# DLRM tower: overlapping the lookup phase and each tile's tail with the next tile's feature transposes, folding the two dense weight blocks, and splitting the start-up loads

A Trainium2 kernel in raw Bass, reviewed for correctness before it was run.

## The reference

~~~python
import numpy as np
import jax
import jax.numpy as jnp
def _softmax(x, axis=-1):
    return jax.nn.softmax(x, axis=axis)
def _gelu(x):
    return jax.nn.gelu(x, approximate=True)
def _silu(x):
    return jax.nn.silu(x)
def _sigmoid(x):
    return jax.nn.sigmoid(x)
def _layernorm(x, axis=-1, eps=1e-05):
    m = jnp.mean(x, axis=axis, keepdims=True)
    v = jnp.var(x, axis=axis, keepdims=True)
    return (x - m) / jnp.sqrt(v + eps)
def _scatter_add(tgt, idx, src, axis=0):
    return tgt.at[idx].add(src)
def _segment_sum(src, seg, n):
    return jax.ops.segment_sum(src, seg, n)
kernel_name = 'mk_dlrm_tower_d1_rec_r8_5e0371'
def setup_inputs(seed: int=0):
    np.random.seed(seed)
    _w = jnp.asarray
    def _rec_inputs():
        import jax
        import jax.numpy as jnp
        _tk = jax.random.key(seed)
        ids = jnp.stack([jax.random.randint(jax.random.fold_in(_tk, 200 + f), (512,), 0, v, jnp.int32) for f, v in enumerate([1000, 125000, 1250, 1250, 12500, 1250, 12500, 1250, 12500, 12500, 1000, 1000, 1250, 12500, 1250, 12500, 1000, 1250, 1000, 12500, 12500, 1250, 1250, 1000, 1250, 1000])], axis=1)
        tbl_0 = 0.05 * jax.random.normal(jax.random.fold_in(_tk, 500 + 0), (1000, 128), jnp.float32)
        tbl_1 = 0.05 * jax.random.normal(jax.random.fold_in(_tk, 500 + 1), (125000, 128), jnp.float32)
        tbl_2 = 0.05 * jax.random.normal(jax.random.fold_in(_tk, 500 + 2), (1250, 128), jnp.float32)
        tbl_3 = 0.05 * jax.random.normal(jax.random.fold_in(_tk, 500 + 3), (1250, 128), jnp.float32)
        tbl_4 = 0.05 * jax.random.normal(jax.random.fold_in(_tk, 500 + 4), (12500, 128), jnp.float32)
        tbl_5 = 0.05 * jax.random.normal(jax.random.fold_in(_tk, 500 + 5), (1250, 128), jnp.float32)
        tbl_6 = 0.05 * jax.random.normal(jax.random.fold_in(_tk, 500 + 6), (12500, 128), jnp.float32)
        tbl_7 = 0.05 * jax.random.normal(jax.random.fold_in(_tk, 500 + 7), (1250, 128), jnp.float32)
        tbl_8 = 0.05 * jax.random.normal(jax.random.fold_in(_tk, 500 + 8), (12500, 128), jnp.float32)
        tbl_9 = 0.05 * jax.random.normal(jax.random.fold_in(_tk, 500 + 9), (12500, 128), jnp.float32)
        tbl_10 = 0.05 * jax.random.normal(jax.random.fold_in(_tk, 500 + 10), (1000, 128), jnp.float32)
        tbl_11 = 0.05 * jax.random.normal(jax.random.fold_in(_tk, 500 + 11), (1000, 128), jnp.float32)
        tbl_12 = 0.05 * jax.random.normal(jax.random.fold_in(_tk, 500 + 12), (1250, 128), jnp.float32)
        tbl_13 = 0.05 * jax.random.normal(jax.random.fold_in(_tk, 500 + 13), (12500, 128), jnp.float32)
        tbl_14 = 0.05 * jax.random.normal(jax.random.fold_in(_tk, 500 + 14), (1250, 128), jnp.float32)
        tbl_15 = 0.05 * jax.random.normal(jax.random.fold_in(_tk, 500 + 15), (12500, 128), jnp.float32)
        tbl_16 = 0.05 * jax.random.normal(jax.random.fold_in(_tk, 500 + 16), (1000, 128), jnp.float32)
        tbl_17 = 0.05 * jax.random.normal(jax.random.fold_in(_tk, 500 + 17), (1250, 128), jnp.float32)
        tbl_18 = 0.05 * jax.random.normal(jax.random.fold_in(_tk, 500 + 18), (1000, 128), jnp.float32)
        tbl_19 = 0.05 * jax.random.normal(jax.random.fold_in(_tk, 500 + 19), (12500, 128), jnp.float32)
        tbl_20 = 0.05 * jax.random.normal(jax.random.fold_in(_tk, 500 + 20), (12500, 128), jnp.float32)
        tbl_21 = 0.05 * jax.random.normal(jax.random.fold_in(_tk, 500 + 21), (1250, 128), jnp.float32)
        tbl_22 = 0.05 * jax.random.normal(jax.random.fold_in(_tk, 500 + 22), (1250, 128), jnp.float32)
        tbl_23 = 0.05 * jax.random.normal(jax.random.fold_in(_tk, 500 + 23), (1000, 128), jnp.float32)
        tbl_24 = 0.05 * jax.random.normal(jax.random.fold_in(_tk, 500 + 24), (1250, 128), jnp.float32)
        tbl_25 = 0.05 * jax.random.normal(jax.random.fold_in(_tk, 500 + 25), (1000, 128), jnp.float32)
        _rk = jax.random.fold_in(_tk, 7)
        r_dense_features = -0.000520686 + 1.00062 * jax.random.normal(jax.random.fold_in(_rk, 101), (512, 128), jnp.float32)
        W_top1 = 0.0405887 * jax.random.normal(jax.random.fold_in(_tk, 801), (607, 512), jnp.float32)
        W_top2 = 0.0441942 * jax.random.normal(jax.random.fold_in(_tk, 802), (512, 256), jnp.float32)
        W_top3 = 0.0625 * jax.random.normal(jax.random.fold_in(_tk, 803), (256, 1), jnp.float32)
        b_top1 = jnp.zeros((512,), jnp.float32)
        b_top2 = jnp.zeros((256,), jnp.float32)
        return (r_dense_features, ids, tbl_0, tbl_1, tbl_2, tbl_3, tbl_4, tbl_5, tbl_6, tbl_7, tbl_8, tbl_9, tbl_10, tbl_11, tbl_12, tbl_13, tbl_14, tbl_15, tbl_16, tbl_17, tbl_18, tbl_19, tbl_20, tbl_21, tbl_22, tbl_23, tbl_24, tbl_25, W_top1, b_top1, W_top2, b_top2, W_top3)
    r_dense_features, ids, tbl_0, tbl_1, tbl_2, tbl_3, tbl_4, tbl_5, tbl_6, tbl_7, tbl_8, tbl_9, tbl_10, tbl_11, tbl_12, tbl_13, tbl_14, tbl_15, tbl_16, tbl_17, tbl_18, tbl_19, tbl_20, tbl_21, tbl_22, tbl_23, tbl_24, tbl_25, W_top1, b_top1, W_top2, b_top2, W_top3 = _rec_inputs()
    def _L0_rec_setup():
        import jax, jax.numpy as jnp
        import numpy as np
        NUM_SPARSE = 26
        EMBED_DIM = 128
        BATCH = 2048
        key = jax.random.key(seed)
        k1, k2 = jax.random.split(key)
        dense_features = jax.random.normal(k1, (BATCH, EMBED_DIM), dtype=jnp.float32)
        sparse_features = jax.random.normal(k2, (BATCH, NUM_SPARSE, EMBED_DIM), dtype=jnp.float32)
        return {'dense_features': dense_features, 'sparse_features': sparse_features}
    _L0_rec_all = _L0_rec_setup()
    _L0_rec_in = {k: v for k, v in _L0_rec_all.items() if k in ()}
    del _L0_rec_all
    return {'r_dense_features': r_dense_features, 'ids': ids, 'tbl_0': tbl_0, 'tbl_1': tbl_1, 'tbl_2': tbl_2, 'tbl_3': tbl_3, 'tbl_4': tbl_4, 'tbl_5': tbl_5, 'tbl_6': tbl_6, 'tbl_7': tbl_7, 'tbl_8': tbl_8, 'tbl_9': tbl_9, 'tbl_10': tbl_10, 'tbl_11': tbl_11, 'tbl_12': tbl_12, 'tbl_13': tbl_13, 'tbl_14': tbl_14, 'tbl_15': tbl_15, 'tbl_16': tbl_16, 'tbl_17': tbl_17, 'tbl_18': tbl_18, 'tbl_19': tbl_19, 'tbl_20': tbl_20, 'tbl_21': tbl_21, 'tbl_22': tbl_22, 'tbl_23': tbl_23, 'tbl_24': tbl_24, 'tbl_25': tbl_25, 'W_top1': W_top1, 'b_top1': b_top1, 'W_top2': W_top2, 'b_top2': b_top2, 'W_top3': W_top3}
def reference(r_dense_features, ids, tbl_0, tbl_1, tbl_2, tbl_3, tbl_4, tbl_5, tbl_6, tbl_7, tbl_8, tbl_9, tbl_10, tbl_11, tbl_12, tbl_13, tbl_14, tbl_15, tbl_16, tbl_17, tbl_18, tbl_19, tbl_20, tbl_21, tbl_22, tbl_23, tbl_24, tbl_25, W_top1, b_top1, W_top2, b_top2, W_top3):
    import jax
    import jax.numpy as jnp
    def _L0_rec_ref(dense_features, sparse_features):
        import jax, jax.numpy as jnp
        import numpy as np
        NUM_SPARSE = 26
        EMBED_DIM = 128
        BATCH = 2048
        F = NUM_SPARSE + 1
        combined = jnp.concatenate([dense_features[:, None, :], sparse_features], axis=1)
        interactions = jnp.einsum('bfd,bgd->bfg', combined, combined)
        iu, ju = jnp.triu_indices(F, k=1)
        interactions_flat = interactions[:, iu, ju]
        return jnp.concatenate([dense_features, interactions_flat], axis=1)
    e = jnp.stack([tbl_0[ids[:, 0]], tbl_1[ids[:, 1]], tbl_2[ids[:, 2]], tbl_3[ids[:, 3]], tbl_4[ids[:, 4]], tbl_5[ids[:, 5]], tbl_6[ids[:, 6]], tbl_7[ids[:, 7]], tbl_8[ids[:, 8]], tbl_9[ids[:, 9]], tbl_10[ids[:, 10]], tbl_11[ids[:, 11]], tbl_12[ids[:, 12]], tbl_13[ids[:, 13]], tbl_14[ids[:, 14]], tbl_15[ids[:, 15]], tbl_16[ids[:, 16]], tbl_17[ids[:, 17]], tbl_18[ids[:, 18]], tbl_19[ids[:, 19]], tbl_20[ids[:, 20]], tbl_21[ids[:, 21]], tbl_22[ids[:, 22]], tbl_23[ids[:, 23]], tbl_24[ids[:, 24]], tbl_25[ids[:, 25]]], axis=1)
    z = _L0_rec_ref(r_dense_features, e)
    z = z.reshape(z.shape[0], -1)
    h = jnp.concatenate([z, r_dense_features], axis=1)
    h = jnp.maximum(h @ W_top1 + b_top1, 0.0)
    h = jnp.maximum(h @ W_top2 + b_top2, 0.0)
    y = h @ W_top3
    return y
_drawn_inputs = setup_inputs
def setup_inputs(seed=0):
    import zlib
    import numpy as np
    out = dict(_drawn_inputs(seed))
    spreads = {'b_top1': (0.0, 0.1), 'b_top2': (0.0, 0.1)}
    factors = {}
    for name, (base, spread) in spreads.items():
        noise = np.random.default_rng([zlib.crc32(name.encode()), seed]).standard_normal(out[name].shape)
        drawn = base * np.exp(spread * noise) if base else spread * noise
        out[name] = jnp.asarray(drawn.astype(out[name].dtype))
    for name, factor in factors.items():
        out[name] = (out[name] * factor).astype(out[name].dtype)
    return out
~~~

## The kernel before

This version passed the check below.

~~~python
from contextlib import ExitStack
import concourse.bass as bass
from concourse import mybir
F32 = mybir.dt.float32
F32R = mybir.dt.float32r
I32 = mybir.dt.int32
U32 = mybir.dt.uint32
ALU = mybir.AluOpType
ACT = mybir.ActivationFunctionType
P = 128
N_TABLES = 26
N_FEATURES = N_TABLES + 1
PAD = 32
QUARTERS = 4
JQ = P // QUARTERS
GATHER_GROUP = 4
ONE_HOT_TABLES = [0, 10, 11, 16, 18, 23]
GATHERED_TABLES = [n for n in range(N_TABLES) if n not in ONE_HOT_TABLES]
N_ONE_HOT = len(ONE_HOT_TABLES)
N_GATHERED = len(GATHERED_TABLES)
SLOTS = [0] + [n + 1 for n in ONE_HOT_TABLES] + [n + 1 for n in GATHERED_TABLES]
LANES = 4
BLOCKS = -(-N_FEATURES // LANES)
BLOCK_ROWS = [min(LANES * c + LANES - 1, N_FEATURES - 1) for c in range(BLOCKS)]
BLOCK_AT = [sum(BLOCK_ROWS[:c]) for c in range(BLOCKS)]
PAIR_ROWS = sum(BLOCK_ROWS)
def dlrm_tower(nc, dense, ids_gather, ids_one_hot, tables, w_dense, w_pairs, b1, w2, b2, w3, out):
    batch = dense.shape[0]
    tiles = batch // P
    rows = tables[ONE_HOT_TABLES[0]].shape[0]
    KR = 125
    chunks = rows // KR
    hidden1 = w_dense.shape[2]
    hidden2 = w2.shape[1]
    n1, n2 = hidden1 // P, hidden2 // P
    assert all(tables[n].shape[0] == rows for n in ONE_HOT_TABLES) and rows == KR * chunks
    moved = 1 + N_GATHERED
    groups = [range(a, min(a + GATHER_GROUP, moved)) for a in range(0, moved, GATHER_GROUP)]
    NG = len(groups)
    act_groups = len(range(0, NG, 2))
    dve_groups = NG - act_groups
    HALF = JQ // 2
    def slot(m):
        return 0 if m == 0 else N_ONE_HOT + m
    with ExitStack() as ctx:
        def sb(name, shape, dt=F32):
            return ctx.enter_context(nc.sbuf_tensor(name, shape, dt))
        def psum(name, shape):
            return ctx.enter_context(nc.psum_tensor(name, shape, F32))
        def sem(name):
            return ctx.enter_context(nc.semaphore(name))
        ident = sb("ident", [P, P])
        row_id = sb("row_id", [KR, chunks])
        idx = sb("idx", [P, 2, N_GATHERED], I32)
        ids_all = sb("ids_all", [KR, N_ONE_HOT, batch], I32)
        table = sb("table", [KR, N_ONE_HOT, chunks, P])
        table_hi = [sb(f"table_hi{i}", [KR, chunks, P], F32R) for i in range(2)]
        table_lo = [sb(f"table_lo{i}", [KR, chunks, P], F32R) for i in range(2)]
        one_hot = [sb(f"one_hot{i}", [KR, chunks, batch], F32R) for i in range(2)]
        looked_up = sb("looked_up", [P, N_ONE_HOT, batch])
        e = sb("e", [P, moved, P])
        eT = sb("eT", [P, P, PAD])
        gram = sb("gram", [P, LANES * BLOCKS, JQ])
        pairs_t = sb("pairs_t", [P, QUARTERS, PAIR_ROWS])
        pairs = sb("pairs", [PAIR_ROWS, LANES, P])
        wd = sb("wd", [P, 2, hidden1])
        wp = sb("wp", [PAIR_ROWS, LANES, hidden1])
        w2s = sb("w2s", [P, n1, hidden2])
        w3s = sb("w3s", [P, n2])
        b1s = sb("b1s", [P, n1])
        b2s = sb("b2s", [P, n2])
        h1 = sb("h1", [P, n1, P])
        h2 = sb("h2", [P, n2, P])
        y = sb("y", [1, batch])
        ps_x = [psum(f"ps_x{i}", [P, GATHER_GROUP, P]) for i in range(2)]
        ps_g = [psum(f"ps_g{i}", [P, 512]) for i in range(2)]
        ps_t = [psum(f"ps_t{i}", [P, 4, P]) for i in range(2)]
        ps_h = [psum(f"ps_h{i}", [P, n1 // 2, P]) for i in range(2)]
        ps_z = [ps_g[i][:, 0:2 * P].rearrange("p (q s) -> p q s", q=2) for i in range(2)]
        ps_h2 = [ps_t[i][:, 0, :] for i in range(n2)]
        ps_y = ps_g[1][0:1, 0:P]
        s_idx = [sem(f"s_idx{i}") for i in range(2)]
        s_ids_all = sem("s_ids_all")
        s_table = [sem(f"s_table{i}") for i in range(N_ONE_HOT)]
        s_dense = sem("s_dense")
        s_w = sem("s_w")
        s_gathered = [sem(f"s_gathered{i}") for i in range(NG)]
        s_const = sem("s_const")
        s_hi = sem("s_hi")
        s_lo = sem("s_lo")
        s_one_hot = sem("s_one_hot")
        s_lookup = sem("s_lookup")
        s_looked_up = sem("s_looked_up")
        s_zero = sem("s_zero")
        s_moved = sem("s_moved")
        s_x_act = sem("s_x_act")
        s_x_dve = sem("s_x_dve")
        s_slots = sem("s_slots")
        s_gram = sem("s_gram")
        s_gram_act = sem("s_gram_act")
        s_gram_dve = sem("s_gram_dve")
        s_turn = sem("s_turn")
        s_turn_act = sem("s_turn_act")
        s_turn_dve = sem("s_turn_dve")
        s_pairs = sem("s_pairs")
        s_pairs_act = sem("s_pairs_act")
        s_pairs_dve = sem("s_pairs_dve")
        s_h1 = sem("s_h1")
        s_h1_act = sem("s_h1_act")
        s_h1_dve = sem("s_h1_dve")
        s_h2 = sem("s_h2")
        s_h2_act = sem("s_h2_act")
        s_h2_dve = sem("s_h2_dve")
        s_y = sem("s_y")
        s_y_row = sem("s_y_row")
        s_out = sem("s_out")
        block = ctx.enter_context(nc.Block())
        @block.sync
        def _(sp):
            for t in range(2):
                sp.dma_start(idx[:, t, :], ids_gather[t]).then_inc(s_idx[t], 16)
            sp.dma_start(ids_all[:], ids_one_hot.partition_broadcast(KR)).then_inc(s_ids_all, 16)
            for i, n in enumerate(ONE_HOT_TABLES):
                sp.dma_start(table[:, i], tables[n].rearrange("(p c) d -> p c d", c=chunks)).then_inc(s_table[i], 16)
            sp.dma_start(wd[:], w_dense.rearrange("s p n -> p s n")).then_inc(s_w, 16)
            sp.dma_start(wp[:], w_pairs.rearrange("a p n -> p a n")).then_inc(s_w, 16)
            sp.dma_start(w2s[:], w2.rearrange("(c p) n -> p c n", p=P)).then_inc(s_w, 16)
            sp.dma_start(w3s[:], w3).then_inc(s_w, 16)
            sp.dma_start(b1s[:], b1).then_inc(s_w, 16)
            sp.dma_start(b2s[:], b2).then_inc(s_w, 16)
            for t in range(1, tiles):
                if t + 1 < tiles:
                    for g in range(NG):
                        sp.wait_ge(s_gathered[g], 16 * t * len([m for m in groups[g] if m]))
                    sp.dma_start(idx[:, (t + 1) % 2, :], ids_gather[t + 1]).then_inc(s_idx[(t + 1) % 2], 16)
                sp.wait_ge(s_moved, NG * (t - 1) + 1)
                sp.dma_start(e[:, 0, :], dense[t * P:(t + 1) * P, :]).then_inc(s_dense, 16)
            sp.wait_ge(s_y_row, tiles)
            sp.dma_start(out.rearrange("b o -> o b"), y[:]).then_inc(s_out, 16)
            sp.wait_ge(s_out, 16)
        @block.gpsimd
        def _(pool):
            pool.memset(ident[:], 0.0).then_inc(s_const, 1)
            pool.iota(row_id[:], [[1, chunks]], base=0, channel_multiplier=chunks,
                      allow_small_or_imprecise_dtypes=True).then_inc(s_const, 1)
            pool.wait_ge(s_const, 1)
            pool.affine_select(out=ident[:], in_=ident[:], compare_op=ALU.not_equal, fill=1.0, base=0,
                               pattern=[[-1, P]], channel_multiplier=1).then_inc(s_const, 1)
            for t in range(tiles):
                pool.wait_ge(s_idx[t % 2], 16 * (t // 2 + 1))
                for g, group in enumerate(groups):
                    if t:
                        pool.wait_ge(s_moved, NG * (t - 1) + g + 1)
                    for m in group:
                        if m:
                            pool.indirect_dma_start(
                                e[:, m, :], None, tables[GATHERED_TABLES[m - 1]],
                                bass.IndirectOffsetOnAxis(ap=idx[:, t % 2, m - 1:m].bitcast(U32), axis=0),
                            ).then_inc(s_gathered[g], 16)
        @block.scalar
        def _(act):
            act.dma_start(e[:, 0, :], dense[0:P, :]).then_inc(s_dense, 16)
            for n in range(N_ONE_HOT):
                act.wait_ge(s_table[n], 16)
                if n >= 2:
                    act.wait_ge(s_lookup, n - 1)
                act.activation(table_hi[n % 2][:], table[:, n], ACT.Copy).then_inc(s_hi, 1)
                if n:
                    act.wait_ge(s_lookup, n)
                    act.copy(looked_up[:, n - 1, :], ps_g[(n - 1) % 2][:]).then_inc(s_looked_up, 1)
            act.wait_ge(s_lookup, N_ONE_HOT)
            act.copy(looked_up[:, N_ONE_HOT - 1, :], ps_g[(N_ONE_HOT - 1) % 2][:]).then_inc(s_looked_up, 1)
            act.wait_ge(s_w, 96)
            act.wait_ge(s_zero, 2)
            with act.Fori(0, tiles) as t:
                act.wait_ge(s_gram, 2 * t)
                for i, g in enumerate(range(0, NG, 2)):
                    act.wait_ge(s_moved, NG * t + g + 1)
                    n = len(groups[g])
                    parts = [(0, 0, 1), (slot(1), 1, n)] if g == 0 else [(slot(groups[g][0]), 0, n)]
                    for at, a, b in parts:
                        last = act.copy(eT[:, :, at:at + b - a].rearrange("p s f -> p f s"), ps_x[0][:, a:b, :])
                    last.then_inc(s_x_act, 1)
                act.wait_ge(s_gram, 2 * t + 1)
                act.copy(gram[:, 0:N_FEATURES, 0:HALF].rearrange("p g j -> p j g"),
                         ps_g[0][:, 0:HALF * N_FEATURES].rearrange("p (j g) -> p j g", g=N_FEATURES)).then_inc(s_gram_act, 1)
                act.wait_ge(s_turn, 2 * t + 1)
                for c in range(4):
                    last = act.copy(pairs_t[:, :, BLOCK_AT[c]:BLOCK_AT[c] + BLOCK_ROWS[c]],
                                    ps_t[0][:, c, :].rearrange("p (q f) -> p q f", f=PAD)[:, :, 0:BLOCK_ROWS[c]])
                last.then_inc(s_turn_act, 1)
                act.wait_ge(s_pairs, t + 1)
                for q in range(2):
                    last = act.copy(pairs[:, :, q * JQ:(q + 1) * JQ],
                                    ps_z[0][0:PAIR_ROWS, q, :].rearrange("p (a j) -> p a j", j=JQ))
                last.then_inc(s_pairs_act, 1)
                act.wait_ge(s_h1, 2 * t + 1)
                for n in range(n1 // 2):
                    act.activation(h1[:, n, :], ps_h[0][:, n, :], ACT.Relu, bias=b1s[:, n:n + 1]).then_inc(s_h1_act, 1)
                for n in range(0, n2, 2):
                    act.wait_ge(s_h2, n2 * t + n + 1)
                    act.activation(h2[:, n, :], ps_h2[n], ACT.Relu, bias=b2s[:, n:n + 1]).then_inc(s_h2_act, 1)
        @block.vector
        def _(dve):
            dve.memset(eT[:, :, N_FEATURES:PAD], 0.0).then_inc(s_zero, 1)
            dve.memset(gram[:, N_FEATURES:LANES * BLOCKS, :], 0.0).then_inc(s_zero, 1)
            dve.wait_ge(s_const, 2)
            dve.wait_ge(s_ids_all, 16)
            for n in range(N_ONE_HOT):
                if n >= 2:
                    dve.wait_ge(s_lookup, n - 1)
                for c in range(chunks):
                    last = dve.tensor_scalar(one_hot[n % 2][:, c, :], ids_all[:, n, :], row_id[:, c:c + 1], None,
                                             ALU.is_equal)
                last.then_inc(s_one_hot, 1)
                dve.wait_ge(s_hi, n + 1)
                dve.tensor_tensor(table_lo[n % 2][:], table[:, n], table_hi[n % 2][:].bitcast(F32),
                                  ALU.subtract).then_inc(s_lo, 1)
            dve.wait_ge(s_looked_up, N_ONE_HOT)
            dve.wait_ge(s_w, 96)
            with dve.Fori(0, tiles) as t:
                dve.wait_ge(s_gram, 2 * t)
                dve.tensor_copy(eT[:, :, 1:1 + N_ONE_HOT].rearrange("p s f -> p f s"),
                                looked_up[:, :, bass.ts(t, P)]).then_inc(s_slots, 1)
                for i, g in enumerate(range(1, NG, 2)):
                    dve.wait_ge(s_moved, NG * t + g + 1)
                    n = len(groups[g])
                    at = slot(groups[g][0])
                    dve.tensor_copy(eT[:, :, at:at + n].rearrange("p s f -> p f s"), ps_x[1][:, 0:n, :]).then_inc(s_x_dve, 1)
                dve.wait_ge(s_gram, 2 * t + 2)
                dve.tensor_copy(gram[:, 0:N_FEATURES, HALF:JQ].rearrange("p g j -> p j g"),
                                ps_g[1][:, 0:HALF * N_FEATURES].rearrange("p (j g) -> p j g", g=N_FEATURES)).then_inc(s_gram_dve, 1)
                dve.wait_ge(s_turn, 2 * t + 2)
                for c in range(4, BLOCKS):
                    last = dve.tensor_copy(pairs_t[:, :, BLOCK_AT[c]:BLOCK_AT[c] + BLOCK_ROWS[c]],
                                           ps_t[1][:, c - 4, :].rearrange("p (q f) -> p q f", f=PAD)[:, :, 0:BLOCK_ROWS[c]])
                last.then_inc(s_turn_dve, 1)
                dve.wait_ge(s_pairs, t + 1)
                for q in range(2, QUARTERS):
                    last = dve.tensor_copy(pairs[:, :, q * JQ:(q + 1) * JQ],
                                           ps_z[1][0:PAIR_ROWS, q - 2, :].rearrange("p (a j) -> p a j", j=JQ))
                last.then_inc(s_pairs_dve, 1)
                dve.wait_ge(s_h1, 2 * t + 2)
                for n in range(n1 // 2, n1):
                    dve.tensor_scalar(h1[:, n, :], ps_h[1][:, n - n1 // 2, :], b1s[:, n:n + 1], 0.0, ALU.add, ALU.max).then_inc(s_h1_dve, 1)
                for n in range(1, n2, 2):
                    dve.wait_ge(s_h2, n2 * t + n + 1)
                    dve.tensor_scalar(h2[:, n, :], ps_h2[n], b2s[:, n:n + 1], 0.0, ALU.add, ALU.max).then_inc(s_h2_dve, 1)
                dve.wait_ge(s_y, t + 1)
                dve.tensor_copy(y[0:1, bass.ts(t, P)], ps_y).then_inc(s_y_row, 1)
        @block.tensor
        def _(pe):
            for n in range(N_ONE_HOT):
                pe.wait_ge(s_one_hot, n + 1)
                pe.wait_ge(s_lo, n + 1)
                if n >= 2:
                    pe.wait_ge(s_looked_up, n - 1)
                for i, half in enumerate((table_hi, table_lo)):
                    for c in range(chunks):
                        last = pe.matmul(ps_g[n % 2][:], half[n % 2][:, c, :], one_hot[n % 2][:, c, :],
                                         start=(i == 0 and c == 0), stop=(i == 1 and c == chunks - 1))
                last.then_inc(s_lookup, 1)
            pe.wait_ge(s_looked_up, N_ONE_HOT)
            pe.wait_ge(s_const, 3)
            pe.wait_ge(s_w, 96)
            pe.wait_ge(s_zero, 2)
            with pe.Fori(0, tiles) as t:
                for g, group in enumerate(groups):
                    if g == 0:
                        pe.wait_ge(s_dense, 16 * t + 16)
                    pe.wait_ge(s_gathered[g], 16 * len([m for m in group if m]) * (t + 1))
                    if g % 2 == 0:
                        pe.wait_ge(s_x_act, act_groups * t + g // 2)
                    else:
                        pe.wait_ge(s_x_dve, dve_groups * t + g // 2)
                    for i, m in enumerate(group):
                        last = pe.transpose(ps_x[g % 2][:, i, :], e[:, m, :], ident[:])
                    last.then_inc(s_moved, 1)
                pe.wait_ge(s_x_act, act_groups * t + act_groups)
                pe.wait_ge(s_x_dve, dve_groups * t + dve_groups)
                pe.wait_ge(s_slots, t + 1)
                for j in range(JQ):
                    at = (j % HALF) * N_FEATURES
                    for q in range(QUARTERS):
                        s = q * JQ + j
                        last = pe.matmul(ps_g[j // HALF][q * PAD:(q + 1) * PAD, at:at + N_FEATURES], eT[:, s, :],
                                         eT[:, s, 0:N_FEATURES], start=True, stop=True, tile_position=(0, q * PAD))
                    if j % HALF == HALF - 1:
                        last.then_inc(s_gram, 1)
                for n in range(n1):
                    for i in range(2):
                        pe.matmul(ps_h[n // 2][:, n % 2, :], wd[:, i, n * P:(n + 1) * P], eT[:, :, 0],
                                  start=(n % 2 == 0 and i == 0), stop=False, skip_group_check=True)
                pe.wait_ge(s_gram_act, t + 1)
                pe.wait_ge(s_gram_dve, t + 1)
                for c in range(BLOCKS):
                    last = pe.transpose(ps_t[c // 4][:, c % 4, :],
                                        gram[:, LANES * c:LANES * c + LANES, :].rearrange("p g j -> p (g j)"), ident[:])
                    if c in (3, BLOCKS - 1):
                        last.then_inc(s_turn, 1)
                pe.wait_ge(s_turn_act, t + 1)
                pe.wait_ge(s_turn_dve, t + 1)
                for q in range(QUARTERS):
                    last = pe.transpose(ps_z[q // 2][0:PAIR_ROWS, q % 2, :], pairs_t[:, q, :], ident[:])
                last.then_inc(s_pairs, 1)
                pe.wait_ge(s_pairs_act, t + 1)
                pe.wait_ge(s_pairs_dve, t + 1)
                for n in range(n1):
                    for a in range(LANES):
                        last = pe.matmul(ps_h[n // 2][:, n % 2, :], wp[:, a, n * P:(n + 1) * P], pairs[:, a, :],
                                         start=False, stop=(a == LANES - 1), skip_group_check=True)
                    if n % 2:
                        last.then_inc(s_h1, 1)
                for n in range(n2):
                    for k in range(n1):
                        if n == 0 and k < n1 // 2:
                            pe.wait_ge(s_h1_act, (n1 // 2) * t + k + 1)
                        elif n == 0:
                            pe.wait_ge(s_h1_dve, (n1 // 2) * t + k - n1 // 2 + 1)
                        last = pe.matmul(ps_h2[n], w2s[:, k, n * P:(n + 1) * P], h1[:, k, :],
                                         start=(k == 0), stop=(k == n1 - 1))
                    last.then_inc(s_h2, 1)
                pe.wait_ge(s_h2_act, t + 1)
                pe.wait_ge(s_h2_dve, t + 1)
                for n in range(n2):
                    last = pe.matmul(ps_y, w3s[:, n:n + 1], h2[:, n, :], start=(n == 0), stop=(n == n2 - 1))
                last.then_inc(s_y, 1)
                pe.wait_ge(s_y_row, t + 1)
def kernel(**inputs):
    import numpy as np
    import concourse.bacc as bacc
    from concourse.bass_utils import run_bass_kernel_spmd
    nc = bacc.Bacc("TRN2", target_bir_lowering=False, num_devices=1)
    given = {name: np.asarray(a) for name, a in inputs.items()}
    batch = given["ids"].shape[0]
    w1 = given["W_top1"]
    zero_row = w1.shape[0]
    row_of, at = {}, P
    for i in range(N_FEATURES):
        for j in range(i + 1, N_FEATURES):
            row_of[i, j] = at
            at += 1
    order = np.full((LANES, PAIR_ROWS), zero_row)
    for a in range(LANES):
        for c in range(BLOCKS):
            g = LANES * c + a
            for f in range(min(g, N_FEATURES - 1) if g < N_FEATURES else 0):
                order[a, BLOCK_AT[c] + f] = row_of[min(SLOTS[f], SLOTS[g]), max(SLOTS[f], SLOTS[g])]
    w1_padded = np.concatenate([w1, np.zeros((1, w1.shape[1]), w1.dtype)])
    arrays = {
        "dense": given["r_dense_features"],
        "ids_gather": given["ids"][:, GATHERED_TABLES].reshape(batch // P, P, N_GATHERED),
        "ids_one_hot": given["ids"].T[ONE_HOT_TABLES],
        "w_dense": np.stack([w1[:P], w1[-P:]]),
        "w_pairs": w1_padded[order],
        "b1": given["b_top1"].reshape(-1, P).T,
        "w2": given["W_top2"],
        "b2": given["b_top2"].reshape(-1, P).T,
        "w3": given["W_top3"].reshape(-1, P).T,
    }
    arrays.update({f"tbl_{n}": given[f"tbl_{n}"] for n in range(N_TABLES)})
    arrays = {name: np.ascontiguousarray(a) for name, a in arrays.items()}
    ap = {name: nc.dram_tensor(name, a.shape, mybir.dt.from_np(a.dtype), kind="ExternalInput").ap()
          for name, a in arrays.items()}
    out = nc.dram_tensor("y_out", (batch, 1), F32, kind="ExternalOutput").ap()
    dlrm_tower(nc, ap["dense"], ap["ids_gather"], ap["ids_one_hot"], [ap[f"tbl_{n}"] for n in range(N_TABLES)],
               ap["w_dense"], ap["w_pairs"], ap["b1"], ap["w2"], ap["b2"], ap["w3"], out)
    r = run_bass_kernel_spmd(nc, [arrays], core_ids=[0])
    return r.results[0]["y_out"]
~~~

## The change

The change keeps the PE and the two copy engines busier by software-pipelining the tiles. Tile 0's feature transposes are interleaved with the six one-hot lookups, and each later tile's transposes and `eT` copies run inside the tail of the tile before it, with the last tile peeled from the loop. All index tiles are loaded once, the one-hot ids arrive per table with their own semaphores, and the `pairs` copies become one instruction per engine. The two dense weight blocks are added once into `wd_sum`, which halves the dense matmuls.

~~~diff
--- before.py
+++ after.py
@@ -38,8 +38,9 @@
     groups = [range(a, min(a + GATHER_GROUP, moved)) for a in range(0, moved, GATHER_GROUP)]
     NG = len(groups)
     act_groups = len(range(0, NG, 2))
     dve_groups = NG - act_groups
+    assert NG == N_ONE_HOT
     HALF = JQ // 2
     def slot(m):
         return 0 if m == 0 else N_ONE_HOT + m
     with ExitStack() as ctx:
@@ -50,9 +51,9 @@
         def sem(name):
             return ctx.enter_context(nc.semaphore(name))
         ident = sb("ident", [P, P])
         row_id = sb("row_id", [KR, chunks])
-        idx = sb("idx", [P, 2, N_GATHERED], I32)
+        idx = sb("idx", [P, tiles, N_GATHERED], I32)
         ids_all = sb("ids_all", [KR, N_ONE_HOT, batch], I32)
         table = sb("table", [KR, N_ONE_HOT, chunks, P])
         table_hi = [sb(f"table_hi{i}", [KR, chunks, P], F32R) for i in range(2)]
         table_lo = [sb(f"table_lo{i}", [KR, chunks, P], F32R) for i in range(2)]
@@ -63,8 +64,9 @@
         gram = sb("gram", [P, LANES * BLOCKS, JQ])
         pairs_t = sb("pairs_t", [P, QUARTERS, PAIR_ROWS])
         pairs = sb("pairs", [PAIR_ROWS, LANES, P])
         wd = sb("wd", [P, 2, hidden1])
+        wd_sum = sb("wd_sum", [P, hidden1])
         wp = sb("wp", [PAIR_ROWS, LANES, hidden1])
         w2s = sb("w2s", [P, n1, hidden2])
         w3s = sb("w3s", [P, n2])
         b1s = sb("b1s", [P, n1])
@@ -78,13 +80,16 @@
         ps_h = [psum(f"ps_h{i}", [P, n1 // 2, P]) for i in range(2)]
         ps_z = [ps_g[i][:, 0:2 * P].rearrange("p (q s) -> p q s", q=2) for i in range(2)]
         ps_h2 = [ps_t[i][:, 0, :] for i in range(n2)]
         ps_y = ps_g[1][0:1, 0:P]
-        s_idx = [sem(f"s_idx{i}") for i in range(2)]
-        s_ids_all = sem("s_ids_all")
+        s_idx = sem("s_idx")
+        s_ids_all = [sem(f"s_ids_all{i}") for i in range(N_ONE_HOT)]
         s_table = [sem(f"s_table{i}") for i in range(N_ONE_HOT)]
         s_dense = sem("s_dense")
+        s_wd = sem("s_wd")
         s_w = sem("s_w")
+        s_wd_sum = sem("s_wd_sum")
+        s_eT_read = sem("s_eT_read")
         s_gathered = [sem(f"s_gathered{i}") for i in range(NG)]
         s_const = sem("s_const")
         s_hi = sem("s_hi")
         s_lo = sem("s_lo")
@@ -116,24 +121,18 @@
         s_out = sem("s_out")
         block = ctx.enter_context(nc.Block())
         @block.sync
         def _(sp):
-            for t in range(2):
-                sp.dma_start(idx[:, t, :], ids_gather[t]).then_inc(s_idx[t], 16)
-            sp.dma_start(ids_all[:], ids_one_hot.partition_broadcast(KR)).then_inc(s_ids_all, 16)
             for i, n in enumerate(ONE_HOT_TABLES):
+                sp.dma_start(ids_all[:, i, :], ids_one_hot[i].partition_broadcast(KR)).then_inc(s_ids_all[i], 16)
                 sp.dma_start(table[:, i], tables[n].rearrange("(p c) d -> p c d", c=chunks)).then_inc(s_table[i], 16)
-            sp.dma_start(wd[:], w_dense.rearrange("s p n -> p s n")).then_inc(s_w, 16)
+            sp.dma_start(wd[:], w_dense.rearrange("s p n -> p s n")).then_inc(s_wd, 16)
             sp.dma_start(wp[:], w_pairs.rearrange("a p n -> p a n")).then_inc(s_w, 16)
             sp.dma_start(w2s[:], w2.rearrange("(c p) n -> p c n", p=P)).then_inc(s_w, 16)
             sp.dma_start(w3s[:], w3).then_inc(s_w, 16)
             sp.dma_start(b1s[:], b1).then_inc(s_w, 16)
             sp.dma_start(b2s[:], b2).then_inc(s_w, 16)
             for t in range(1, tiles):
-                if t + 1 < tiles:
-                    for g in range(NG):
-                        sp.wait_ge(s_gathered[g], 16 * t * len([m for m in groups[g] if m]))
-                    sp.dma_start(idx[:, (t + 1) % 2, :], ids_gather[t + 1]).then_inc(s_idx[(t + 1) % 2], 16)
                 sp.wait_ge(s_moved, NG * (t - 1) + 1)
                 sp.dma_start(e[:, 0, :], dense[t * P:(t + 1) * P, :]).then_inc(s_dense, 16)
             sp.wait_ge(s_y_row, tiles)
             sp.dma_start(out.rearrange("b o -> o b"), y[:]).then_inc(s_out, 16)
@@ -145,21 +144,54 @@
                       allow_small_or_imprecise_dtypes=True).then_inc(s_const, 1)
             pool.wait_ge(s_const, 1)
             pool.affine_select(out=ident[:], in_=ident[:], compare_op=ALU.not_equal, fill=1.0, base=0,
                                pattern=[[-1, P]], channel_multiplier=1).then_inc(s_const, 1)
+            pool.wait_ge(s_idx, 16)
             for t in range(tiles):
-                pool.wait_ge(s_idx[t % 2], 16 * (t // 2 + 1))
                 for g, group in enumerate(groups):
                     if t:
                         pool.wait_ge(s_moved, NG * (t - 1) + g + 1)
                     for m in group:
                         if m:
                             pool.indirect_dma_start(
                                 e[:, m, :], None, tables[GATHERED_TABLES[m - 1]],
-                                bass.IndirectOffsetOnAxis(ap=idx[:, t % 2, m - 1:m].bitcast(U32), axis=0),
+                                bass.IndirectOffsetOnAxis(ap=idx[:, t, m - 1:m].bitcast(U32), axis=0),
                             ).then_inc(s_gathered[g], 16)
         @block.scalar
         def _(act):
+            def to_eT(g):
+                group = groups[g]
+                parts = [(0, 0, 1), (slot(1), 1, len(group))] if g == 0 else [(slot(group[0]), 0, len(group))]
+                for at, a, b in parts:
+                    last = act.copy(eT[:, :, at:at + b - a].rearrange("p s f -> p f s"), ps_x[0][:, a:b, :])
+                last.then_inc(s_x_act, 1)
+            def tile(t, more):
+                act.wait_ge(s_gram, 2 * t + 1)
+                act.copy(gram[:, 0:N_FEATURES, 0:HALF].rearrange("p g j -> p j g"),
+                         ps_g[0][:, 0:HALF * N_FEATURES].rearrange("p (j g) -> p j g", g=N_FEATURES)).then_inc(s_gram_act, 1)
+                act.wait_ge(s_turn, 2 * t + 1)
+                for c in range(4):
+                    last = act.copy(pairs_t[:, :, BLOCK_AT[c]:BLOCK_AT[c] + BLOCK_ROWS[c]],
+                                    ps_t[0][:, c, :].rearrange("p (q f) -> p q f", f=PAD)[:, :, 0:BLOCK_ROWS[c]])
+                last.then_inc(s_turn_act, 1)
+                act.wait_ge(s_pairs, t + 1)
+                act.copy(pairs[:, :, 0:2 * JQ].rearrange("p a (q j) -> p q a j", j=JQ),
+                         ps_z[0][0:PAIR_ROWS].rearrange("p q (a j) -> p q a j", j=JQ)).then_inc(s_pairs_act, 1)
+                if more:
+                    act.wait_ge(s_eT_read, t + 1)
+                    act.wait_ge(s_moved, NG * (t + 1) + 1)
+                    to_eT(0)
+                act.wait_ge(s_h1, 2 * t + 1)
+                for n in range(n1 // 2):
+                    act.activation(h1[:, n, :], ps_h[0][:, n, :], ACT.Relu, bias=b1s[:, n:n + 1]).then_inc(s_h1_act, 1)
+                for n in range(0, n2, 2):
+                    act.wait_ge(s_h2, n2 * t + n + 1)
+                    act.activation(h2[:, n, :], ps_h2[n], ACT.Relu, bias=b2s[:, n:n + 1]).then_inc(s_h2_act, 1)
+                if more:
+                    for g in range(2, NG, 2):
+                        act.wait_ge(s_moved, NG * (t + 1) + g + 1)
+                        to_eT(g)
+            act.dma_start(idx[:], ids_gather.rearrange("t p f -> p t f")).then_inc(s_idx, 16)
             act.dma_start(e[:, 0, :], dense[0:P, :]).then_inc(s_dense, 16)
             for n in range(N_ONE_HOT):
                 act.wait_ge(s_table[n], 16)
                 if n >= 2:
@@ -167,47 +199,61 @@
                 act.activation(table_hi[n % 2][:], table[:, n], ACT.Copy).then_inc(s_hi, 1)
                 if n:
                     act.wait_ge(s_lookup, n)
                     act.copy(looked_up[:, n - 1, :], ps_g[(n - 1) % 2][:]).then_inc(s_looked_up, 1)
+                if n % 2:
+                    act.wait_ge(s_moved, n)
+                    to_eT(n - 1)
             act.wait_ge(s_lookup, N_ONE_HOT)
             act.copy(looked_up[:, N_ONE_HOT - 1, :], ps_g[(N_ONE_HOT - 1) % 2][:]).then_inc(s_looked_up, 1)
-            act.wait_ge(s_w, 96)
-            act.wait_ge(s_zero, 2)
-            with act.Fori(0, tiles) as t:
-                act.wait_ge(s_gram, 2 * t)
-                for i, g in enumerate(range(0, NG, 2)):
-                    act.wait_ge(s_moved, NG * t + g + 1)
-                    n = len(groups[g])
-                    parts = [(0, 0, 1), (slot(1), 1, n)] if g == 0 else [(slot(groups[g][0]), 0, n)]
-                    for at, a, b in parts:
-                        last = act.copy(eT[:, :, at:at + b - a].rearrange("p s f -> p f s"), ps_x[0][:, a:b, :])
-                    last.then_inc(s_x_act, 1)
-                act.wait_ge(s_gram, 2 * t + 1)
-                act.copy(gram[:, 0:N_FEATURES, 0:HALF].rearrange("p g j -> p j g"),
-                         ps_g[0][:, 0:HALF * N_FEATURES].rearrange("p (j g) -> p j g", g=N_FEATURES)).then_inc(s_gram_act, 1)
-                act.wait_ge(s_turn, 2 * t + 1)
-                for c in range(4):
-                    last = act.copy(pairs_t[:, :, BLOCK_AT[c]:BLOCK_AT[c] + BLOCK_ROWS[c]],
-                                    ps_t[0][:, c, :].rearrange("p (q f) -> p q f", f=PAD)[:, :, 0:BLOCK_ROWS[c]])
-                last.then_inc(s_turn_act, 1)
-                act.wait_ge(s_pairs, t + 1)
-                for q in range(2):
-                    last = act.copy(pairs[:, :, q * JQ:(q + 1) * JQ],
-                                    ps_z[0][0:PAIR_ROWS, q, :].rearrange("p (a j) -> p a j", j=JQ))
-                last.then_inc(s_pairs_act, 1)
-                act.wait_ge(s_h1, 2 * t + 1)
-                for n in range(n1 // 2):
-                    act.activation(h1[:, n, :], ps_h[0][:, n, :], ACT.Relu, bias=b1s[:, n:n + 1]).then_inc(s_h1_act, 1)
-                for n in range(0, n2, 2):
-                    act.wait_ge(s_h2, n2 * t + n + 1)
-                    act.activation(h2[:, n, :], ps_h2[n], ACT.Relu, bias=b2s[:, n:n + 1]).then_inc(s_h2_act, 1)
+            act.wait_ge(s_w, 16 * 5)
+            with act.Fori(0, tiles - 1) as t:
+                tile(t, True)
+            tile(tiles - 1, False)
         @block.vector
         def _(dve):
+            def to_eT(g):
+                group = groups[g]
+                at = slot(group[0])
+                dve.tensor_copy(eT[:, :, at:at + len(group)].rearrange("p s f -> p f s"),
+                                ps_x[1][:, 0:len(group), :]).then_inc(s_x_dve, 1)
+            def one_hot_slots(t):
+                dve.tensor_copy(eT[:, :, 1:1 + N_ONE_HOT].rearrange("p s f -> p f s"),
+                                looked_up[:, :, bass.ts(t, P)]).then_inc(s_slots, 1)
+            def tile(t, more):
+                dve.wait_ge(s_gram, 2 * t + 2)
+                dve.tensor_copy(gram[:, 0:N_FEATURES, HALF:JQ].rearrange("p g j -> p j g"),
+                                ps_g[1][:, 0:HALF * N_FEATURES].rearrange("p (j g) -> p j g", g=N_FEATURES)).then_inc(s_gram_dve, 1)
+                dve.wait_ge(s_turn, 2 * t + 2)
+                for c in range(4, BLOCKS):
+                    last = dve.tensor_copy(pairs_t[:, :, BLOCK_AT[c]:BLOCK_AT[c] + BLOCK_ROWS[c]],
+                                           ps_t[1][:, c - 4, :].rearrange("p (q f) -> p q f", f=PAD)[:, :, 0:BLOCK_ROWS[c]])
+                last.then_inc(s_turn_dve, 1)
+                dve.wait_ge(s_pairs, t + 1)
+                dve.tensor_copy(pairs[:, :, 2 * JQ:4 * JQ].rearrange("p a (q j) -> p q a j", j=JQ),
+                                ps_z[1][0:PAIR_ROWS].rearrange("p q (a j) -> p q a j", j=JQ)).then_inc(s_pairs_dve, 1)
+                if more:
+                    dve.wait_ge(s_eT_read, t + 1)
+                    one_hot_slots(t + 1)
+                    dve.wait_ge(s_moved, NG * (t + 1) + 2)
+                    to_eT(1)
+                dve.wait_ge(s_h1, 2 * t + 2)
+                for n in range(n1 // 2, n1):
+                    dve.tensor_scalar(h1[:, n, :], ps_h[1][:, n - n1 // 2, :], b1s[:, n:n + 1], 0.0, ALU.add, ALU.max).then_inc(s_h1_dve, 1)
+                for n in range(1, n2, 2):
+                    dve.wait_ge(s_h2, n2 * t + n + 1)
+                    dve.tensor_scalar(h2[:, n, :], ps_h2[n], b2s[:, n:n + 1], 0.0, ALU.add, ALU.max).then_inc(s_h2_dve, 1)
+                dve.wait_ge(s_y, t + 1)
+                dve.tensor_copy(y[0:1, bass.ts(t, P)], ps_y).then_inc(s_y_row, 1)
+                if more:
+                    for g in range(3, NG, 2):
+                        dve.wait_ge(s_moved, NG * (t + 1) + g + 1)
+                        to_eT(g)
             dve.memset(eT[:, :, N_FEATURES:PAD], 0.0).then_inc(s_zero, 1)
             dve.memset(gram[:, N_FEATURES:LANES * BLOCKS, :], 0.0).then_inc(s_zero, 1)
             dve.wait_ge(s_const, 2)
-            dve.wait_ge(s_ids_all, 16)
             for n in range(N_ONE_HOT):
+                dve.wait_ge(s_ids_all[n], 16)
                 if n >= 2:
                     dve.wait_ge(s_lookup, n - 1)
                 for c in range(chunks):
                     last = dve.tensor_scalar(one_hot[n % 2][:, c, :], ids_all[:, n, :], row_id[:, c:c + 1], None,
@@ -215,70 +261,39 @@
                 last.then_inc(s_one_hot, 1)
                 dve.wait_ge(s_hi, n + 1)
                 dve.tensor_tensor(table_lo[n % 2][:], table[:, n], table_hi[n % 2][:].bitcast(F32),
                                   ALU.subtract).then_inc(s_lo, 1)
+                if n and n % 2 == 0:
+                    dve.wait_ge(s_moved, n)
+                    to_eT(n - 1)
+            dve.wait_ge(s_wd, 16)
+            dve.tensor_tensor(wd_sum[:], wd[:, 0, :], wd[:, 1, :], ALU.add).then_inc(s_wd_sum, 1)
+            dve.wait_ge(s_moved, NG)
+            to_eT(NG - 1)
             dve.wait_ge(s_looked_up, N_ONE_HOT)
-            dve.wait_ge(s_w, 96)
-            with dve.Fori(0, tiles) as t:
-                dve.wait_ge(s_gram, 2 * t)
-                dve.tensor_copy(eT[:, :, 1:1 + N_ONE_HOT].rearrange("p s f -> p f s"),
-                                looked_up[:, :, bass.ts(t, P)]).then_inc(s_slots, 1)
-                for i, g in enumerate(range(1, NG, 2)):
-                    dve.wait_ge(s_moved, NG * t + g + 1)
-                    n = len(groups[g])
-                    at = slot(groups[g][0])
-                    dve.tensor_copy(eT[:, :, at:at + n].rearrange("p s f -> p f s"), ps_x[1][:, 0:n, :]).then_inc(s_x_dve, 1)
-                dve.wait_ge(s_gram, 2 * t + 2)
-                dve.tensor_copy(gram[:, 0:N_FEATURES, HALF:JQ].rearrange("p g j -> p j g"),
-                                ps_g[1][:, 0:HALF * N_FEATURES].rearrange("p (j g) -> p j g", g=N_FEATURES)).then_inc(s_gram_dve, 1)
-                dve.wait_ge(s_turn, 2 * t + 2)
-                for c in range(4, BLOCKS):
-                    last = dve.tensor_copy(pairs_t[:, :, BLOCK_AT[c]:BLOCK_AT[c] + BLOCK_ROWS[c]],
-                                           ps_t[1][:, c - 4, :].rearrange("p (q f) -> p q f", f=PAD)[:, :, 0:BLOCK_ROWS[c]])
-                last.then_inc(s_turn_dve, 1)
-                dve.wait_ge(s_pairs, t + 1)
-                for q in range(2, QUARTERS):
-                    last = dve.tensor_copy(pairs[:, :, q * JQ:(q + 1) * JQ],
-                                           ps_z[1][0:PAIR_ROWS, q - 2, :].rearrange("p (a j) -> p a j", j=JQ))
-                last.then_inc(s_pairs_dve, 1)
-                dve.wait_ge(s_h1, 2 * t + 2)
-                for n in range(n1 // 2, n1):
-                    dve.tensor_scalar(h1[:, n, :], ps_h[1][:, n - n1 // 2, :], b1s[:, n:n + 1], 0.0, ALU.add, ALU.max).then_inc(s_h1_dve, 1)
-                for n in range(1, n2, 2):
-                    dve.wait_ge(s_h2, n2 * t + n + 1)
-                    dve.tensor_scalar(h2[:, n, :], ps_h2[n], b2s[:, n:n + 1], 0.0, ALU.add, ALU.max).then_inc(s_h2_dve, 1)
-                dve.wait_ge(s_y, t + 1)
-                dve.tensor_copy(y[0:1, bass.ts(t, P)], ps_y).then_inc(s_y_row, 1)
+            one_hot_slots(0)
+            dve.wait_ge(s_w, 16 * 5)
+            with dve.Fori(0, tiles - 1) as t:
+                tile(t, True)
+            tile(tiles - 1, False)
         @block.tensor
         def _(pe):
-            for n in range(N_ONE_HOT):
-                pe.wait_ge(s_one_hot, n + 1)
-                pe.wait_ge(s_lo, n + 1)
-                if n >= 2:
-                    pe.wait_ge(s_looked_up, n - 1)
-                for i, half in enumerate((table_hi, table_lo)):
-                    for c in range(chunks):
-                        last = pe.matmul(ps_g[n % 2][:], half[n % 2][:, c, :], one_hot[n % 2][:, c, :],
-                                         start=(i == 0 and c == 0), stop=(i == 1 and c == chunks - 1))
-                last.then_inc(s_lookup, 1)
-            pe.wait_ge(s_looked_up, N_ONE_HOT)
-            pe.wait_ge(s_const, 3)
-            pe.wait_ge(s_w, 96)
-            pe.wait_ge(s_zero, 2)
-            with pe.Fori(0, tiles) as t:
-                for g, group in enumerate(groups):
-                    if g == 0:
-                        pe.wait_ge(s_dense, 16 * t + 16)
-                    pe.wait_ge(s_gathered[g], 16 * len([m for m in group if m]) * (t + 1))
-                    if g % 2 == 0:
-                        pe.wait_ge(s_x_act, act_groups * t + g // 2)
-                    else:
-                        pe.wait_ge(s_x_dve, dve_groups * t + g // 2)
-                    for i, m in enumerate(group):
-                        last = pe.transpose(ps_x[g % 2][:, i, :], e[:, m, :], ident[:])
-                    last.then_inc(s_moved, 1)
-                pe.wait_ge(s_x_act, act_groups * t + act_groups)
-                pe.wait_ge(s_x_dve, dve_groups * t + dve_groups)
+            def move(t, g):
+                if g == 0:
+                    pe.wait_ge(s_dense, 16 * t + 16)
+                pe.wait_ge(s_gathered[g], 16 * len([m for m in groups[g] if m]) * (t + 1))
+                for i, m in enumerate(groups[g]):
+                    last = pe.transpose(ps_x[g % 2][:, i, :], e[:, m, :], ident[:])
+                last.then_inc(s_moved, 1)
+            def move_next(t, g):
+                if g % 2 == 0:
+                    pe.wait_ge(s_x_act, act_groups * (t + 1) + g // 2)
+                else:
+                    pe.wait_ge(s_x_dve, dve_groups * (t + 1) + g // 2)
+                move(t + 1, g)
+            def tile(t, more):
+                pe.wait_ge(s_x_act, act_groups * (t + 1))
+                pe.wait_ge(s_x_dve, dve_groups * (t + 1))
                 pe.wait_ge(s_slots, t + 1)
                 for j in range(JQ):
                     at = (j % HALF) * N_FEATURES
                     for q in range(QUARTERS):
@@ -287,23 +302,27 @@
                                          eT[:, s, 0:N_FEATURES], start=True, stop=True, tile_position=(0, q * PAD))
                     if j % HALF == HALF - 1:
                         last.then_inc(s_gram, 1)
                 for n in range(n1):
-                    for i in range(2):
-                        pe.matmul(ps_h[n // 2][:, n % 2, :], wd[:, i, n * P:(n + 1) * P], eT[:, :, 0],
-                                  start=(n % 2 == 0 and i == 0), stop=False, skip_group_check=True)
+                    last = pe.matmul(ps_h[n // 2][:, n % 2, :], wd_sum[:, n * P:(n + 1) * P], eT[:, :, 0],
+                              start=(n % 2 == 0), stop=False, skip_group_check=True)
+                last.then_inc(s_eT_read, 1)
                 pe.wait_ge(s_gram_act, t + 1)
                 pe.wait_ge(s_gram_dve, t + 1)
                 for c in range(BLOCKS):
                     last = pe.transpose(ps_t[c // 4][:, c % 4, :],
                                         gram[:, LANES * c:LANES * c + LANES, :].rearrange("p g j -> p (g j)"), ident[:])
                     if c in (3, BLOCKS - 1):
                         last.then_inc(s_turn, 1)
+                if more:
+                    move_next(t, 0)
                 pe.wait_ge(s_turn_act, t + 1)
                 pe.wait_ge(s_turn_dve, t + 1)
                 for q in range(QUARTERS):
                     last = pe.transpose(ps_z[q // 2][0:PAIR_ROWS, q % 2, :], pairs_t[:, q, :], ident[:])
                 last.then_inc(s_pairs, 1)
+                if more:
+                    move_next(t, 1)
                 pe.wait_ge(s_pairs_act, t + 1)
                 pe.wait_ge(s_pairs_dve, t + 1)
                 for n in range(n1):
                     for a in range(LANES):
@@ -324,9 +343,33 @@
                 pe.wait_ge(s_h2_dve, t + 1)
                 for n in range(n2):
                     last = pe.matmul(ps_y, w3s[:, n:n + 1], h2[:, n, :], start=(n == 0), stop=(n == n2 - 1))
                 last.then_inc(s_y, 1)
-                pe.wait_ge(s_y_row, t + 1)
+                if more:
+                    for g in range(2, NG):
+                        move_next(t, g)
+                    pe.wait_ge(s_y_row, t + 1)
+            pe.wait_ge(s_const, 3)
+            for n in range(N_ONE_HOT):
+                pe.wait_ge(s_one_hot, n + 1)
+                pe.wait_ge(s_lo, n + 1)
+                if n >= 2:
+                    pe.wait_ge(s_looked_up, n - 1)
+                for i, half in enumerate((table_hi, table_lo)):
+                    for c in range(chunks):
+                        last = pe.matmul(ps_g[n % 2][:], half[n % 2][:, c, :], one_hot[n % 2][:, c, :],
+                                         start=(i == 0 and c == 0), stop=(i == 1 and c == chunks - 1))
+                last.then_inc(s_lookup, 1)
+                if n >= 2:
+                    pe.wait_ge(s_x_act if n % 2 == 0 else s_x_dve, n // 2)
+                move(0, n)
+            pe.wait_ge(s_looked_up, N_ONE_HOT)
+            pe.wait_ge(s_wd_sum, 1)
+            pe.wait_ge(s_w, 16 * 5)
+            pe.wait_ge(s_zero, 2)
+            with pe.Fori(0, tiles - 1) as t:
+                tile(t, True)
+            tile(tiles - 1, False)
 def kernel(**inputs):
     import numpy as np
     import concourse.bacc as bacc
     from concourse.bass_utils import run_bass_kernel_spmd
~~~

## The check

The check is the build for the chip, then a run in the instruction-level simulator with its race detector on. The run must end, and the outputs must be finite and agree with the reference within bounds. The ways it can end:

A. it passes
B. a data race: two accesses to the same memory (SBUF, PSUM or DRAM) that nothing orders, a PSUM bank conflict among them
C. a semaphore race: a wait that different increments can meet, or an increment or clear that is not ordered with a wait and can change what the wait sees
D. deadlock or hang: instructions wait on each other for ever, whether the build finds the cycle, the simulator stops, or the run times out
E. NaN or inf turns up in an output or on the way
F. wrong values: finite, but they differ from the reference by more than the check allows
G. a read of memory that was never written or still holds another tile's data, or an access out of bounds
H. the build refuses the kernel: no space, an operand or instruction that the hardware rules do not allow, or a check of the builder such as low-precision accumulation
I. the chip stops the program with an error

## The review, before the run

Sizes: `tiles`=4, `moved`=21, `NG`=6, `act_groups`=`dve_groups`=3, `N_ONE_HOT`=6. The new assert holds.

**Lookup phase, deadlock.**
- PE runs lookup n, then `move(0, n)`, so `s_moved` becomes n+1.
- ACT drains groups 0, 2, 4 at n=1, 3, 5 after `s_moved`≥n. DVE drains 1 and 3 at n=2, 4, and 5 after the loop.
- PE at n=2..5 needs `s_x_act`≥1, `s_x_dve`≥1, `s_x_act`≥2, `s_x_dve`≥2.
- Example: PE n=4 needs `s_lo`≥5, hence `s_hi`≥5, hence ACT past `to_eT(2)`, hence `s_moved`≥3, which PE gave at n=2.
- DVE issues `s_lo` for n before it waits `s_moved`≥n, so PE is never held by that wait. No cycle.

**`ps_x` reuse.**
- Groups 0 and 1 of tile 0 are first uses.
- In the loop, `move_next(t, g)` waits for `3*(t+1) + g//2` on the engine that last read that bank. For g=0 and 1 that is the previous tile's last drain; for g=2..5 it is the drain two groups back.
- Three drains per engine per tile (one early, two at the tail) keep these counts exact through the peeled tile, which waits for 12.

**`eT`, the least-trusted place.** It is single-buffered and now rewritten during its own tile.
- `s_eT_read` is attached to the last dense matmul, which follows all the gram matmuls in PE order. PE matmuls complete in order, as the Trainium skill's TensorE page states.
- ACT and DVE both wait `s_eT_read`≥t+1 before their first write for t+1; their later writes follow in program order.
- PE reads again only after `s_x_act`, `s_x_dve` and `s_slots`≥t+2.
- ACT no longer waits `s_zero`, but the memsets cover `eT` columns 27:32 and `gram` row 27, which ACT never writes. PE still waits `s_zero`≥2. Interleaved unordered slot writes by ACT and DVE were already present in the passing version.

**Loop order.**
- - `move_next(t, 0)` precedes PE's `s_turn_act` wait and needs, besides the next tile's dense load and gathers, only drains already counted.
- `move_next(t, 1)` follows the `s_pairs` increment, so ACT and DVE can reach their waits.
- At the tail, group 4 needs ACT's drain of group 2 and group 5 needs DVE's drain of group 3. DVE gets there after the `ps_y` copy, whose `s_y` is already given.

**Other PSUM banks.**
- `ps_y` and `ps_z` alias `ps_g`. PE waits `s_pairs_act`, `s_pairs_dve` and finally `s_y_row` before the next gram; the peeled tile has no successor.
- `ps_h2` aliases `ps_t`, guarded by `s_turn_*` and `s_h2_*`.
- `ps_h` is reused after the `s_h1_*` waits. `start=(n % 2 == 0)` clears each bank once, and n odd overwrites on clear bits, as before.
- The extra transposes write only `ps_x`, so open `ps_h` sums survive.

**DMA.**
- `e[:, m]` is refilled after `s_moved`≥6(t-1)+g+1. Each `s_gathered[g]` reaches its full total before its next gather is issued.
- `idx` is written once and waited at 16, so its old reuse hazard is gone.
- `s_w` now counts five loads and all three waits are 80. `wd` has `s_wd`; `wd_sum` has `s_wd_sum`.
- `s_dense` increments stay serialised through `s_moved`.

**Shapes.**
- The merged copy gives `pairs[p, a, 32q+j] = ps_z[p, q, 32a+j]`, same as the old per-q copies, with three free dims.
- `ids_one_hot[i].partition_broadcast(KR)` is [125, 512], matching `ids_all[:, i, :]`.
- `bass.ts(t + 1, P)` ends at 512 for t=2.
- SBUF is about 157 KB per partition, under the limit.

**Numerics.** `dense@A + dense@B = dense@(A+B)` in fp32, since `h` holds the dense features twice. Only rounding changes.

Residual doubt lies in nested register expressions such as `(t + 1) + 1`, and the builder's view of the four-dimensional copies.

A 0.88, B 0.04, C 0.01, D 0.02, E 0.005, F 0.015, G 0.01, H 0.015, I 0.005

Forecast: A

## The result

The version passed the check.

## Why

The version passed. No run with a part left out is shown, so the ordering arguments come from the code; the passing earlier version settles a few points.

**`eT`, single-buffered and rewritten inside its own tile.**
- PE reads it in the gram matmuls and then in the dense matmuls, the last of which carries `last.then_inc(s_eT_read, 1)`. ACT and DVE both run `wait_ge(s_eT_read, t + 1)` before their first write for the next tile.
- That wait has a backup. Both engines have already passed `wait_ge(s_pairs, t + 1)`, an increment that comes later in PE order than every `eT` read of the tile.
- In the other direction, PE starts the next gram only after `s_x_act`, `s_x_dve` and `s_slots` reach that tile's counts.
- Slip (not run): placing `one_hot_slots(t + 1)`, without its `s_eT_read` wait, before DVE's wait for `2 * t + 2` on `s_gram`. It could overwrite slots that gram matmuls still read.

**`ps_x`, two banks for six groups.**
- `move_next` waits for `act_groups * (t + 1) + g // 2` or the DVE twin, which is 3(t+1) + g//2.
- For g=0 and g=1 this counts all drains of the current tile. For g=4 it is one more than for g=2, namely the drain of group 2.
- Each engine drains once early and twice at the tail, so three per tile. The peeled tile needs 12 and gets 12.
- Slip (not run): dropping the wait for g=4 or g=5. PE could write a bank before the copy engine has drained group 2 or 3 from it. For g=0 and g=1 the waits at the head of PE's `tile` already ask for the same counts.

**The interleaved lookup phase.**
- In PE order, `move(0, n)` follows lookup n and makes `s_moved` n+1.
- ACT at odd n waits for `s_moved`≥n, which needs only PE's previous step. DVE at n=2 and n=4 does the same, after it has issued `s_lo`.
- Slip (not run): ACT waiting for n+2 at n=1. PE would need `s_lo`≥3, hence `s_hi`≥3, which stands after ACT's wait. That is a deadlock.

**The tail.**
- PE gives `s_y` before its tail moves. DVE copies `ps_y`, then drains group 3, and of the tail moves only that of group 5 needs that drain.
- `pe.wait_ge(s_y_row, t + 1)` still stands before the next gram writes `ps_g[1]`.

**DMA counts.**
- `wd` left `s_w`, so five loads give 80, and all three engines wait for `16 * 5`. A wait left at 96 (not run) would never be met.
- `idx` has one writer and one wait for 16, so its old reuse no longer exists.

**Accumulation.**
- With `start=(n % 2 == 0)`, the even block clears its bank and the odd block overwrites on clear bits. This is the earlier version's pattern. That version passed, which supports `ps_h0` and `ps_h1` not sharing a bank: in a shared bank the later `start` would have cleared the first pair's bits.
- `move_next` writes only `ps_x`, so the open sums survive it.

**Values.** `h` contains the dense features twice, so adding the two weight blocks changes only rounding. The merged `pairs` copy has the same index map as the two copies it replaces.

**Not settled:** which of the overlapping guards the race detector relied on, the margin of the comparison, and whether the version is faster.

## On a chip

The pass leaves open real DMA and engine timing, the speed gained, and what the chip's fp32 matmuls give where the simulator's arithmetic differs; no chip run is shown. By the Trainium skill's PSUM page, a bank collision on the chip ends with an error status and may corrupt data, so the `ps_x` and `ps_g` waits matter as much there.

## The review in hindsight

The forecast was right. The deciding step was counting `s_moved`, `s_x_act` and `s_x_dve` through the lookup phase, the loop and the peeled tile, together with the chain "PE n=4 needs `s_lo`≥5, hence `s_hi`≥5". That closed both the deadlock and the reuse of `ps_x`.

One omission is small, and the step itself was right. The review made `s_eT_read` the guard of `eT` and called that the least-trusted place. It did not mention that ACT and DVE have already waited for `s_pairs`≥t+1, which PE gives after all `eT` reads of the tile. The place therefore had a second guard that the review did not name.

The closing doubt about the four-dimensional copies and nested loop expressions could not be closed from the code; the pass closed it.

## What to carry to other kernels

When work for the next trip is pulled into the current one, list for each single-buffered tensor the last read of this trip and the first write for the next, and find the wait between them. Then count increments per trip for every semaphore, including the prologue and a peeled last trip. When a load moves to its own semaphore, recount every wait on the old one. On PE, where the TensorE page says matmuls complete in program order, an increment attached to a later matmul also covers the reads of the matmuls before it; one on a trailing nop, with no covering wait or drain before it, does not.
